# A change to a kernel

A Trainium2 kernel in raw Bass. Each change is traced through the code before it is run; then its result is given, and at the end why.

## The inputs

From the reference program:

~~~python
kernel_name = 'mk_sandwich_d1_jaxref_r4_adb6c4'
~~~

The reference program's inputs, by name, type and shape:

~~~text
L0_attn_hidden_states: float32 [4, 1024, 256]
L0_attn_attention_mask: float32 [4, 256]
L0_attn_rel_embeddings: float32 [128, 256]
L0_attn_Wq: float32 [256, 256]
L0_attn_bq: float32 [256]
L0_attn_Wk: float32 [256, 256]
L0_attn_bk: float32 [256]
L0_attn_Wv: float32 [256, 256]
L0_attn_bv: float32 [256]
L0_attn_Wo: float32 [256, 256]
L0_attn_bo: float32 [256]
L0_attn_ln_scale: float32 [256]
L0_attn_ln_bias: float32 [256]
L0_ffn_W1: float32 [8, 256, 1024]
L0_ffn_b1: float32 [8, 1024]
L0_ffn_W2: float32 [8, 1024, 256]
L0_ffn_b2: float32 [8, 256]
L0_ffn_Wr: float32 [256, 8]
L0_ffn_br: float32 [8]
~~~

## The kernel

This version passes the check below. Parts that the changes do not touch are left out, as marked.

~~~python
from contextlib import ExitStack
import numpy as np
import concourse.bass as bass
from concourse import mybir
from concourse.alu_op_type import AluOpType as ALU
F32 = mybir.dt.float32
BF16 = mybir.dt.bfloat16
I32 = mybir.dt.int32
U32 = mybir.dt.uint32
ACT = mybir.ActivationFunctionType
AX = mybir.AxisListType
P = 128
B, S, D = 4, 1024, 256
TOK = B * S
NT = TOK // P
H, DH = 16, 16
N = B * H
QT = S // P
SPAN = 64
NBUCKET = 2 * SPAN
MAX_REL = 128
SCALE = float(1.0 / np.sqrt(np.float32(DH * 3)))
E, HID = 8, 1024
ET = NT + E
W3 = 3 * P
BAND = 2 * P - 1
PARTS = 3
QPARTS = (0, 1, 0, 0, 1, 2)
KPARTS = (0, 1, 1, 2, 0, 0)
KROWS = len(QPARTS) * DH
XROWS = KROWS + 9
EPS, EPS_ATT = 1e-5, 1e-7
ROUND = float(1.5 * 2 ** 23)
# ... lines 34 to 69 left out
def build(nc, x, Wq, bq, Wk, bk, Wv, bv, Wo, bo, rel_emb, ln_s, ln_b, W1, b1, W2, b2, Wr, br,
          c_pick, c_masks, c_fold, c_side, c_steps, out):
    ctx = ExitStack()
    with ctx:
        def sem(name):
            return ctx.enter_context(nc.semaphore(name))
        def dram(name, shape, dt=F32):
            return nc.dram_tensor(name, shape, dt)
# ... lines 78 to 101 left out
def view(t, offset, dims):
    return bass.AP(tensor=t, offset=offset, ap=dims)
class Stages:
    def __init__(self, semaphore, *names):
        self.sem, self.names = semaphore, names
    def after(self, step, name):
        return step * len(self.names) + (self.names.index(name) + 2)
    def before(self, step):
        return step * len(self.names) + 1
def spread(nc, sem, Wk, bk, rel_emb, c_pick, c_masks, c_side, pick_d, skew_d, xs_d, posT_d):
    with ExitStack() as ctx:
        def sb(name, shape, dt=F32):
            return ctx.enter_context(nc.sbuf_tensor("s_" + name, shape, dt))
        def ps(name, shape):
            return ctx.enter_context(nc.psum_tensor("s_" + name, shape, F32))
# ... lines 117 to 136 left out
        def _(sp):
            loads = [(wk[:, :, :], Wk.rearrange("(k p) n -> p k n", p=P)),
                     (bk_row[:, :], bk.rearrange("(a n) -> a n", a=1)),
                     (pick[:, 0, :], c_pick[0, :, :]), (pick[:, 1, :], c_pick[1, :, :]),
                     (masks[:, :, :], c_masks), (side[:, :, :], c_side), (rel[:, :], rel_emb)]
            assert len(loads) == 7
            for dst, src in loads:
                sp.dma_start(dst, src, allow_slow_non_contiguous=True).then_inc(loaded, 16)
            sp.wait_ge(dve_made, 1)
            for i in range(2):
                for j in range(2):
                    for t in range(QT):
                        sp.dma_start(skew_d[i, j, t, :].rearrange("(p w) -> p w", p=P),
                                     zeros[:, :]).then_inc(stored, 16)
            with sp.Fori(0, ET) as t:
                sp.dma_start(xs_d[bass.ts(t, P), :], zeros[:, 0:D]).then_inc(stored, 16)
            sp.wait_ge(dve_made, 4)
            sp.wait_ge(act_made, 6)
            for b in range(B):
                for tab in range(2):
                    for n in range(PARTS):
                        sp.dma_start(pick_d[tab, n, b * D:(b + 1) * D, :].rearrange("(c p) v -> p c v", p=P),
                                     part[:, n, tab, :, :]).then_inc(stored, 16)
            sp.dma_start(posT_d[:, :], far_w[:, :, :, :].rearrange("p c s h -> p (c s h)")).then_inc(stored, 16)
            sp.wait_ge(stored, 16 * (4 * QT + ET + B * 2 * PARTS + 1))
        @block.tensor
        def _(pe):
            pe.wait_ge(loaded, 16 * 7)
            ident = masks[:, 4, :]
            for c in range(2):
                last = nc.tensor.transpose(relT_ps[:, c, :], rel[:, c * P:(c + 1) * P], ident)
            last.then_inc(pe_made, 1)
            pe.wait_ge(act_made, 1)
            for c in range(2):
                nc.tensor.matmul(pos_ps[:, :], relT[:, c, :], wk[:, c, :], start=(c == 0), stop=False)
            nc.tensor.matmul(pos_ps[:, :], masks[0:1, 3, :], bk_row[:, :], start=False, stop=True).then_inc(pe_made, 1)
            pe.wait_ge(act_made, 2)
            for c in range(2):
                nc.tensor.transpose(posT_ps[:, c, :], pos[:, c * P:(c + 1) * P], ident)
                for tab in range(2):
                    last = nc.tensor.matmul(pick_ps[:, tab, c, :], pos[:, c * P:(c + 1) * P], pick[:, tab, :],
                                            start=True, stop=True)
            last.then_inc(pe_made, 1)
        @block.scalar
        def _(act):
            act.wait_ge(pe_made, 1)
            nc.scalar.copy(relT[:, :, :], relT_ps[:, :, :]).then_inc(act_made, 1)
            act.wait_ge(pe_made, 2)
            nc.scalar.copy(pos[:, :], pos_ps[:, :]).then_inc(act_made, 1)
            act.wait_ge(pe_made, 3)
            nc.scalar.copy(posT[:, :, :], posT_ps[:, :, 0:P:P - 1]).then_inc(act_made, 1)
            for tab in range(2):
                last = nc.scalar.copy(pick32[:, tab, :, :], pick_ps[:, tab, :, :])
            last.then_inc(act_made, 1)
            act.wait_ge(act_made, 4)
            nc.scalar.copy(part[:, 0, :, :, :], pick32[:, :, :, :]).then_inc(act_made, 1)
            act.wait_ge(dve_made, 3)
            nc.scalar.copy(part[:, 1, :, :, :], rest[:, :, :, :]).then_inc(act_made, 1)
        @block.vector
        def _(dve):
            nc.vector.memset(zeros[:, :], 0.0).then_inc(dve_made, 1)
            dve.wait_ge(loaded, 16 * 7)
            dve.wait_ge(act_made, 3)
            for c in range(2):
                for s in range(2):
                    last = nc.vector.tensor_scalar(far_w[:, c, s, :], side[:, 0, :], posT[:, c, s:s + 1], None, ALU.mult)
            last.then_inc(dve_made, 1)
            dve.wait_ge(act_made, 5)
            nc.vector.tensor_tensor(rest[:, :, :, :], pick32[:, :, :, :], part[:, 0, :, :, :], ALU.subtract).then_inc(dve_made, 1)
            dve.wait_ge(act_made, 6)
            nc.vector.tensor_tensor(part[:, 2, :, :, :], rest[:, :, :, :], part[:, 1, :, :, :], ALU.subtract).then_inc(dve_made, 1)
def project(nc, sem, x, Wq, bq, Wk, bk, Wv, bv, c_masks, posT_d, xn_d, split_d, far_d, v_d):
    G = 512
    GT = G // P
    with ExitStack() as ctx:
        def sb(name, shape, dt=F32):
            return ctx.enter_context(nc.sbuf_tensor("p_" + name, shape, dt))
        def ps(name, shape):
            return ctx.enter_context(nc.psum_tensor("p_" + name, shape, F32))
# ... lines 216 to 238 left out
        STORES = 1 + 2 * 2 * PARTS + 2 * 2 * 2 * PARTS + H
        def hold(eng, semaphore, value):
            eng.wait_ge(semaphore, value)
            eng.sem_inc(held, 1)
        block = ctx.enter_context(nc.Block())
        @block.sync
        def _(sp):
# ... lines 246 to 256 left out
            with sp.Fori(0, B) as b:
                for g in range(2):
# ... lines 259 to 274 left out
                    for m in range(4):
                        for s in range(2):
                            for n in range(PARTS):
                                at = (((m // 2 * 2 + s) * N + m % 2 * 8) * PARTS + n) * S + g * G
                                sp.dma_start(view(far_d, b * (H * PARTS * S) + at, [[PARTS * S, 8], [1, G]]),
                                             far_part[s * 8:(s + 1) * 8, n, m, :]).then_inc(stored, 16)
                    hold(sp, stored, step * (16 * STORES) + 16 * STORES + 16)
        @block.vector
        def _(dve):
# ... lines 284 to 323 left out
        def _(act):
            act.sem_inc(act_s.sem, 1)
            with act.Fori(0, TOK // G) as step:
                s = act_s
                act.wait_ge(dve_s.sem, dve_s.after(step, "eps"))
                nc.scalar.activation(std[:, :], std[:, :], ACT.Sqrt).then_inc(s.sem, 1)
                act.wait_ge(pe_s.sem, pe_s.after(step, "turned"))
                nc.scalar.copy(xT[:, :, :], tr[:, :, :]).then_inc(s.sem, 1)
                act.wait_ge(dve_s.sem, dve_s.after(step, "qk"))
                nc.scalar.copy(part[:, 0, :, :], qk32[:, :, :]).then_inc(s.sem, 1)
                act.wait_ge(dve_s.sem, dve_s.after(step, "rest"))
                nc.scalar.copy(part[:, 1, :, :], rest[:, :, :]).then_inc(s.sem, 1)
                act.wait_ge(pe_s.sem, pe_s.after(step, "far"))
                nc.scalar.copy(far32[:, :, :], big[0:16, :, :]).then_inc(s.sem, 1)
                act.wait_ge(s.sem, s.after(step, "far32"))
                nc.scalar.copy(far_part[:, 0, :, :], far32[:, :, :]).then_inc(s.sem, 1)
                act.wait_ge(dve_s.sem, dve_s.after(step, "far_rest"))
                nc.scalar.copy(far_part[:, 1, :, :], far_rest[:, :, :]).then_inc(s.sem, 1)
        @block.tensor
        def _(pe):
            pe.sem_inc(pe_s.sem, 1)
            pe.wait_ge(loaded, 16 * 8)
            with pe.Fori(0, TOK // G) as step:
                s = pe_s
                pe.wait_ge(dve_s.sem, dve_s.after(step, "normal"))
                for t in range(GT):
                    for k in range(2):
                        last = nc.tensor.transpose(tr[:, k, t * P:(t + 1) * P], xn[:, t, k * P:(k + 1) * P], masks[:, 4, :])
                last.then_inc(s.sem, 1)
                pe.wait_ge(act_s.sem, act_s.after(step, "xT"))
                for m in range(4):
                    w = (wq, wk)[m // 2]
                    for k in range(2):
                        last = nc.tensor.matmul(big[:, m, :], w[:, k, m % 2 * P:(m % 2 + 1) * P], xT[:, k, :],
                                                start=(k == 0), stop=(k == 1))
                last.then_inc(s.sem, 1)
                for t in range(GT):
                    for k in range(2):
                        last = nc.tensor.matmul(v_ps[:, t, :], xT[:, k, t * P:(t + 1) * P], wv[:, k, :],
                                                start=(k == 0), stop=(k == 1))
                last.then_inc(s.sem, 1)
                pe.wait_ge(dve_s.sem, dve_s.after(step, "qk"))
                for m in range(4):
                    last = nc.tensor.matmul(big[0:16, m, :], far_w[:, m % 2, :], qk32[:, m, :], start=True, stop=True)
                last.then_inc(s.sem, 1)
def attend(nc, sem, c_masks, c_fold, split_d, far_d, v_d, pick_d, skew_d, ctx_d):
    SLOT = P * W3 + 2 * P
    HATS = 18
    BUFS = 4
    with ExitStack() as ctx:
        def sb(name, shape, dt=F32):
            return ctx.enter_context(nc.sbuf_tensor("t_" + name, shape, dt))
# ... lines 376 to 378 left out
        zeros = sb("zeros", [9, S], BF16)
        keys = [sb(f"keys{i}", [XROWS, S], BF16) for i in range(BUFS)]
        after = [sb(f"after{i}", [XROWS, S], BF16) for i in range(BUFS)]
        before = [sb(f"before{i}", [XROWS, S], BF16) for i in range(BUFS)]
        rows = [sb(f"rows{i}", [KROWS, 2, 2 * P], BF16) for i in range(BUFS)]
        vals = [sb(f"vals{i}", [P, QT, 32]) for i in range(2)]
        table = sb("table", [P, 2, 4, 2, 2 * P])
# ... lines 386 to 395 left out
        sumT = sb("sumT", [P, 4 * P])
        made = [sb(f"made{i}", [P, QT, DH]) for i in range(2)]
        scores_ps = [ctx.enter_context(nc.psum_tensor(f"t_scores{i}", [P, S], F32)) for i in range(2)]
        table_ps = ctx.enter_context(nc.psum_tensor("t_table_ps", [P, 2, 2 * P], F32))
        turn_ps = [ctx.enter_context(nc.psum_tensor(f"t_turn{i}", [P, 4, P], F32)) for i in range(2)]
        sum_ps = ctx.enter_context(nc.psum_tensor("t_sum_ps", [P, 4 * P], F32))
        held = sem("t_held")
        const_in, set_up, rows_set = sem("t_const_in"), sem("t_set_up"), sem("t_rows_set")
        hats_in = [sem(f"t_hats_in{q}") for q in range(BUFS)]
        vals_in = sem("t_vals_in")
        table_made, table_kept = sem("t_table_made"), sem("t_table_kept")
        side_kept, bend_made, bent_in = sem("t_side_kept"), sem("t_bend_made"), sem("t_bent_in")
        skew_out = sem("t_skew_out")
        skew_in = [[sem(f"t_skew_in{i}{h}") for h in range(2)] for i in range(2)]
        scored, seen, shifted, expd = (sem("t_scored"), sem("t_seen"),
                                               sem("t_shifted"), sem("t_expd"))
        turned = [sem("t_turned0"), sem("t_turned1")]
        kept = [sem("t_kept0"), sem("t_kept1")]
        summed, sum_kept, folded, inverted, ctx_made, ctx_out = (
            sem("t_summed"), sem("t_sum_kept"), sem("t_folded"), sem("t_inverted"), sem("t_ctx_made"),
            sem("t_ctx_out"))
        def hold(eng, semaphore, value):
            eng.wait_ge(semaphore, value)
            eng.sem_inc(held, 1)
        block = ctx.enter_context(nc.Block())
        def units(eng, unit):
            for q in range(BUFS):
                unit(0, q)
            with eng.Fori(1, N // BUFS - 1) as k:
                for q in range(BUFS):
                    unit(k, q)
            for q in range(BUFS):
                unit(N // BUFS - 1, q)
        def below(k, q, count):
            return isinstance(k, int) and BUFS * k + q < count
        def within(k, q):
            return not isinstance(k, int) or BUFS * k + q < N
        def window(t):
            lo, hi = max(t - 1, 0), min(t + 2, QT)
            return lo, hi, (lo - t + 1) * P, (hi - t + 1) * P
        @block.sync
        def _(sp):
            def load_unit(k, q, some):
                n, buf = k * BUFS + q, q % BUFS
                if some == 0 and not below(k, q, BUFS):
                    hold(sp, scored, n * 8 - 24)
                    hold(sp, table_made, n * 8 - 24)
                def stack(dst, tensor, at, part, wide, keys_side):
                    pairs = ((0, 1), (1, 2), (0, 0)) if keys_side else ((0, 1), (0, 0), (1, 2))
# ... lines 445 to 449 left out
                if some == 0:
                    stack(keys[buf], split_d, n * (DH * S) + PARTS * part, part, S, True)
                    stack(after[buf], split_d, n * (DH * S), part, S, False)
                    sp.dma_start(keys[buf][KROWS:KROWS + 6, :],
                                 view(far_d, n * (PARTS * S) + 2 * far, [[far, 2], [S, PARTS], [1, S]])
                                 ).then_inc(hats_in[buf], 16)
                else:
                    stack(before[buf], split_d, n * (DH * S), part, S, False)
                    sp.dma_start(after[buf][KROWS + 6:XROWS, :],
                                 view(far_d, n * (PARTS * S) + far, [[S, PARTS], [1, S]])).then_inc(hats_in[buf], 16)
# ... lines 460 to 464 left out
            def load_vals(k, q):
                n = k * BUFS + q
                if not below(k, q, 2):
                    hold(sp, summed, n * 2 - 2)
                sp.dma_start(vals[q % 2][:, :, 0:DH], view(v_d, n * (S * DH), [[DH, P], [P * DH, QT], [1, DH]])
                             ).then_inc(vals_in, 16)
            def skew_write(k, q, h):
                n, i = k * BUFS + q, q % 2
                hold(sp, table_kept, n * 8 + (4 * h + 4))
                if not below(k, q, 2):
                    hold(sp, skew_in[i][h], k * 64 + q // 2 * 32)
                for tab in range(2):
                    at = ((i * 2 + tab) * QT + 4 * h) * SLOT
                    sp.dma_start(view(skew_d, at + 1, [[W3, P], [SLOT, 4], [1, BAND]]),
                                 table[:, h, :, tab, 0:BAND]).then_inc(skew_out, 16)
            def skew_read(k, q, h):
                n, i = k * BUFS + q, q % 2
                if not below(k, q, 2):
                    hold(sp, scored, n * 8 - 8)
                    hold(sp, shifted, n * 8 - 8)
                hold(sp, skew_out, n * 64 + (h + 1) * 32)
                for tab in range(2):
                    at = ((i * 2 + tab) * QT + 4 * h) * SLOT
                    sp.dma_start(near[i][:, tab, 4 * h:4 * h + 4, :],
                                 view(skew_d, at, [[W3 - 1, P], [SLOT, 4], [1, W3]])).then_inc(skew_in[i][h], 16)
            def store(n, i):
                hold(sp, ctx_made, n * 2 + 2)
                sp.dma_start(view(ctx_d, n * (S * DH), [[DH, P], [P * DH, QT], [1, DH]]),
                             made[i][:, :, :]).then_inc(ctx_out, 16)
            sp.dma_start(masks[:, :, :], c_masks).then_inc(const_in, 16)
            sp.dma_start(fold[:, :], c_fold).then_inc(const_in, 16)
            hold(sp, set_up, 2)
            for i in range(BUFS):
                sp.dma_start(keys[i][KROWS + 6:XROWS, :], ones[0:3, :]).then_inc(rows_set, 16)
                sp.dma_start(after[i][KROWS:KROWS + 3, :], zeros[0:3, :]).then_inc(rows_set, 16)
                sp.dma_start(after[i][KROWS + 3:KROWS + 6, :], ones[0:3, :]).then_inc(rows_set, 16)
                sp.dma_start(before[i][KROWS:KROWS + 3, :], ones[0:3, :]).then_inc(rows_set, 16)
                sp.dma_start(before[i][KROWS + 3:KROWS + 6, :], zeros[0:3, :]).then_inc(rows_set, 16)
            for n in range(BUFS - 1):
                for some in range(2):
                    load_unit(0, n, some)
            load_vals(0, 0)
            for h in range(2):
                skew_write(0, 0, h)
                skew_read(0, 0, h)
            def unit(k, q):
                if within(k, q + 1):
                    skew_write(k, q + 1, 0)
                if within(k, q + 3):
                    load_unit(k, q + 3, 0)
                if within(k, q + 1):
                    skew_read(k, q + 1, 0)
                if within(k, q + 3):
                    load_unit(k, q + 3, 1)
                if within(k, q + 1):
                    load_vals(k, q + 1)
                if within(k, q + 1):
                    skew_write(k, q + 1, 1)
                if not below(k, q, 1):
                    store(k * BUFS + (q - 1), (q - 1) % 2)
                if within(k, q + 1):
                    skew_read(k, q + 1, 1)
            units(sp, unit)
            store(N - 1, 1)
            hold(sp, ctx_out, N * 16)
        @block.tensor
        def _(pe):
            ident = masks[:, 4, :]
            def make_table(k, q, u):
                n, buf = k * BUFS + q, q % BUFS
                if u == 0:
                    pe.wait_ge(hats_in[buf], k * (HATS * 16) + (q // BUFS + 1) * (HATS * 16))
                if not (below(k, q, 1) and u == 0):
                    pe.wait_ge(table_kept, n * 8 + u)
                nc.tensor.matmul(table_ps[:, 0, :], after[buf][0:KROWS, u * P:(u + 1) * P], rows[buf][:, 0, :],
                                 start=True, stop=False)
                nc.tensor.matmul(table_ps[:, 1, :], keys[buf][0:KROWS, u * P:(u + 1) * P], rows[buf][:, 1, :],
                                 start=False, stop=True).then_inc(table_made, 1)
            def score(n, buf, t, first):
                i = buf % 2
                if not (first and t < 2):
                    pe.wait_ge(expd, n * 8 + (t - 1))
                ps = scores_ps[t % 2]
                lo, hi, _, _ = window(t)
                edge = (t + 1) * P
                cuts = sorted({0, 512, S, edge})
                for a, z in zip(cuts[:-1], cuts[1:]):
                    q = after[buf] if z <= edge else before[buf]
                    more = any(j * P // 512 == a // 512 for j in range(lo, hi))
                    nc.tensor.matmul(ps[:, a:z], q[:, t * P:(t + 1) * P], keys[buf][:, a:z],
                                     start=a % 512 == 0, stop=z % 512 == 0 and not more)
                pe.wait_ge(bent_in, n * 2 + (1 if t < 3 else 2))
                for j in range(lo, hi):
                    final = nc.tensor.matmul(ps[:, j * P:(j + 1) * P],
                                             near[i][:, 1, j, (t - j + 1) * P:(t - j + 2) * P], ident,
                                             start=False, stop=(j == hi - 1 or (j + 1) * P == 512), is_transpose=True)
                final.then_inc(scored, 1)
            def turn(n, t, first):
                pe.wait_ge(expd, n * 8 + (t + 1))
                for h in range(2):
                    if not (first and t == 0):
                        pe.wait_ge(kept[h], n * 8 + t)
                    for j in range(4):
                        final = nc.tensor.transpose(turn_ps[h][:, j, :], probs[:, t % 2, (4 * h + j) * P:(4 * h + j + 1) * P], ident)
                    final.then_inc(turned[h], 1)
            def weigh(n, i, half, part, first):
                if part == 0:
                    if half == 0:
                        pe.wait_ge(vals_in, n * 16 + 16)
                    for h in range(2):
                        pe.wait_ge(kept[h], n * 8 + (4 * half + 4))
                    if not (first and half == 0):
                        pe.wait_ge(ctx_made, n * 2 + half)
                for j in range(4 * part, 4 * part + 4):
                    g = j % 4 * 32
                    final = nc.tensor.matmul(sum_ps[g:g + 32, :], vals[i][:, j, :], probsT[:, half, j, :],
                                             start=(part == 0), stop=(part == 1), skip_group_check=True)
                if part == 1:
                    final.then_inc(summed, 1)
            def add_groups(n, half):
                pe.wait_ge(sum_kept, n * 2 + (half + 1))
                for q in range(4):
                    final = nc.tensor.matmul(sum_ps[:, q * DH:(q + 1) * DH], sumT[:, q * P:(q + 1) * P], fold[:, :],
                                             start=True, stop=True)
                final.then_inc(folded, 1)
            pe.wait_ge(const_in, 32)
            pe.wait_ge(rows_set, 16 * 5 * BUFS)
            pe.wait_ge(set_up, 4)
            for j in range(QT + 4):
                make_table(0, j // QT, j % QT)
            def unit(k, q):
                n, i, first = k * BUFS + q, q % 2, below(k, q, 1)
                for t in range(QT):
                    score(n, q, t, first)
                    if t % 4 == 0 and not first:
                        add_groups(n - 1, t // 4)
                    if t >= 2:
                        turn(n, t - 2, first)
                    elif not first:
                        turn(n - 1, QT - 2 + t, False)
                    ahead = q + 1 + t // 4
                    if within(k, ahead):
                        make_table(k, ahead, (t + 4) % QT)
                    if t in (2, 3) and not first:
                        weigh(n - 1, 1 - i, 1, t - 2, False)
                    if t in (6, 7):
                        weigh(n, i, 0, t - 6, first)
            units(pe, unit)
            add_groups(N - 1, 0)
            for t in (QT - 2, QT - 1):
                turn(N - 1, t, False)
            for part in range(2):
                weigh(N - 1, 1, 1, part, False)
            add_groups(N - 1, 1)
        @block.vector
        def _(dve):
            def row_max(n, i, t, first):
                ps = scores_ps[t % 2]
                lo, hi, a, z = window(t)
                dve.wait_ge(bent_in, n * 2 + (1 if t < 4 else 2))
                dve.wait_ge(scored, n * 8 + (t + 1))
                many = 1
                for u, v in ((0, lo * P), (hi * P, S)):
                    if v > u:
                        nc.vector.tensor_reduce(most[:, t % 2, many:many + 1], ps[:, u:v], AX.X, ALU.max)
                        many += 1
                nc.vector.tensor_tensor_reduce(ps[:, lo * P:hi * P], ps[:, lo * P:hi * P], near[i][:, 0, t, a:z],
                                               1.0, -3.0e38, ALU.add, ALU.max, accum_out=most[:, t % 2, 0:1]
                                               ).then_inc(seen, 1)
                dve.wait_ge(seen, n * 8 + (t + 1))
                nc.vector.tensor_scalar(scaled[:, t % 2, 0:many], most[:, t % 2, 0:many], -SCALE, None, ALU.mult, ALU.min,
                                        accum_out=shift[:, t % 2:t % 2 + 1]).then_inc(shifted, 1)
            def keep(n, t, first):
                dve.wait_ge(turned[0], n * 8 + (t + 1))
                if not (first and t < 4):
                    dve.wait_ge(summed, n * 2 + (t // 4 - 1))
                nc.vector.tensor_copy(probsT[:, t // 4, 0:4, t % 4 * P:(t % 4 + 1) * P],
                                      turn_ps[0][:, :, :]).then_inc(kept[0], 1)
            def divide(n, i, half, early):
                nc.vector.reciprocal(inverse[:, half, :], total[:, i, half, :]).then_inc(inverted, 1)
                dve.wait_ge(inverted, n * 2 + (half + 1))
                dve.wait_ge(folded, n * 2 + (half + 1))
                if not early:
                    dve.wait_ge(ctx_out, n * 16 - 16)
                nc.vector.tensor_tensor(made[i][:, 4 * half:4 * half + 4, :],
                                        sum_ps[:, 0:4 * DH].rearrange("p (q d) -> p q d", q=4),
                                        inverse[:, half, :].unsqueeze(2).to_broadcast([P, 4, DH]),
                                        ALU.mult).then_inc(ctx_made, 1)
            nc.vector.memset(ones[:, :], 1.0).then_inc(set_up, 1)
            nc.vector.memset(zeros[:, :], 0.0).then_inc(set_up, 1)
            for i in range(2):
                nc.vector.memset(vals[i][:, :, DH:32], 0.0).then_inc(set_up, 1)
            def unit(k, q):
                n, i, first = k * BUFS + q, q % 2, below(k, q, 1)
                for t in range(QT):
                    row_max(n, i, t, first)
                    if t >= 2:
                        keep(n, t - 2, first)
                    elif not first:
                        keep(n - 1, QT - 2 + t, False)
                    if t % 4 == 0 and not first:
                        divide(n - 1, 1 - i, t // 4, below(k, q, 3))
            units(dve, unit)
            divide(N - 1, 1, 0, False)
            for t in (QT - 2, QT - 1):
                keep(N - 1, t, False)
            divide(N - 1, 1, 1, False)
        @block.scalar
        def _(act):
            def keep_table(k, q, u):
                n = k * BUFS + q
                act.wait_ge(table_made, n * 8 + (u + 1))
                if u % 4 == 0 and not below(k, q, 1):
                    h = u // 4
                    act.wait_ge(skew_out, (n * 2 + (h - 1)) * 32)
                    act.wait_ge(side_kept, n * 2 + (h - 1))
                nc.scalar.copy(table[:, u // 4, u % 4, :, :], table_ps[:, :, :]).then_inc(table_kept, 1)
            def exponent(n, t, i, early):
                act.wait_ge(shifted, n * 8 + (t + 1))
                if not (isinstance(n, int) and n == 0 and t < 2):
                    act.wait_ge(turned[1], n * 8 + (t - 1))
                if t % 4 == 0 and not early:
                    act.wait_ge(ctx_made, n * 2 + (t // 4 - 3))
                nc.scalar.activation(probs[:, t % 2, :], scores_ps[t % 2][:, :], ACT.Exp, bias=shift[:, t % 2:t % 2 + 1],
                                     scale=SCALE, accum_out=total[:, i, t // 4, t % 4:t % 4 + 1]).then_inc(expd, 1)
            def keep(n, t, first):
                act.wait_ge(turned[1], n * 8 + (t + 1))
                if not (first and t < 4):
                    act.wait_ge(summed, n * 2 + (t // 4 - 1))
                nc.scalar.copy(probsT[:, t // 4, 4:8, t % 4 * P:(t % 4 + 1) * P], turn_ps[1][:, :, :]).then_inc(kept[1], 1)
            def keep_sum(n, half, first):
                act.wait_ge(summed, n * 2 + (half + 1))
                if not (first and half == 0):
                    act.wait_ge(folded, n * 2 + half)
                nc.scalar.copy(sumT[:, :], sum_ps[:, :]).then_inc(sum_kept, 1)
            for j in range(QT + 4):
                keep_table(0, j // QT, j % QT)
            def unit(k, q):
                n, i, first = k * BUFS + q, q % 2, below(k, q, 1)
                for t in range(QT):
                    if t % 4 == 0 and not first:
                        keep_sum(n - 1, t // 4, below(k, q, 2))
                    if t >= 2:
                        keep(n, t - 2, first)
                    elif not first:
                        keep(n - 1, QT - 2 + t, False)
                    exponent(n, t, i, below(k, q, 2))
                    ahead = q + 1 + t // 4
                    if within(k, ahead):
                        keep_table(k, ahead, (t + 4) % QT)
            units(act, unit)
            keep_sum(N - 1, 0, False)
            for t in (QT - 2, QT - 1):
                keep(N - 1, t, False)
            keep_sum(N - 1, 1, False)
        @block.gpsimd
        def _(pool):
            def bend(k, q):
                n, i = k * BUFS + q, q % 2
                for h in range(2):
                    pool.wait_ge(table_kept, n * 8 + (4 * h + 4))
                    column = table[:, h, :, :, BAND]
                    nc.gpsimd.tensor_tensor(side[i][:, :, 4 * h:4 * h + 4].rearrange("p a t -> p t a"),
                                            column, masks[:, 3, 0:8].rearrange("p (t a) -> p t a", a=2),
                                            ALU.mult).then_inc(side_kept, 1)
                    pool.wait_ge(side_kept, n * 2 + (h + 1))
                    pool.wait_ge(skew_in[i][h], k * 64 + (q // 2 + 1) * 32)
                    pool.wait_ge(bent_in, n * 2 + h)
                    for tab in range(2):
                        nc.gpsimd.tensor_tensor(bent[:, :, :], masks[:, tab, :].unsqueeze(1).to_broadcast([P, 4, P]),
                                                side[i][:, tab, 4 * h:4 * h + 4].unsqueeze(2).to_broadcast([P, 4, P]),
                                                ALU.mult).then_inc(bend_made, 1)
                        pool.wait_ge(bend_made, n * 6 + (3 * h + 2 * tab + 1))
                        diag = near[i][:, tab, 4 * h:4 * h + 4, P:2 * P]
                        nc.gpsimd.tensor_tensor(diag, diag, bent[:, :, :], ALU.add
                                                ).then_inc((bend_made, bent_in)[tab], 1)
                        if tab == 0:
                            pool.wait_ge(bend_made, n * 6 + (3 * h + 2))
            pool.wait_ge(const_in, 32)
            bend(0, 0)
            def unit(k, q):
                if within(k, q + 1):
                    bend(k, q + 1)
            units(pool, unit)
def mix(nc, sem, x, xn_d, ctx_d, Wo, bo, ln_s, ln_b, Wr, br, c_masks, c_steps, x2_d, xf_d, sort_d, expert_d):
    with ExitStack() as ctx:
        def sb(name, shape, dt=F32):
            return ctx.enter_context(nc.sbuf_tensor("m_" + name, shape, dt))
        def ps(name, shape):
            return ctx.enter_context(nc.psum_tensor("m_" + name, shape, F32))
# ... lines 755 to 773 left out
        SORTED = 21
        sorting = sem("m_sorting")
        sorted_pe = sem("m_sorted_pe")
        def hold(eng, semaphore, value):
            eng.wait_ge(semaphore, value)
            eng.sem_inc(held, 1)
# ... lines 780 to 790 left out
        def _(sp):
            def row(src, n):
                return view(src.tensor, 0, [[0, P], [1, n]])
            loads = [(wo[:, :, :], Wo.rearrange("(k p) n -> p k n", p=P)),
                     (wr[:, :, :], Wr.rearrange("(k p) n -> p k n", p=P)),
                     (bo_b[:, :], row(bo, D)), (ls_b[:, :], row(ln_s, D)), (lb_b[:, :], row(ln_b, D)),
                     (br_b[:, :], row(br, E)), (masks[:, :, :], c_masks), (steps[:, :], c_steps)]
            assert len(loads) == 8
            sp.sem_inc(stored, 16)
            for dst, src in loads:
                sp.dma_start(dst, src, allow_slow_non_contiguous=True).then_inc(loaded, 16)
            with sp.Fori(0, B) as b:
                for q in range(QT):
                    step = b * QT + q
                    row0 = b * S + q * P
                    hold(sp, dve_s.sem, dve_s.before(step))
                    sp.dma_start(ctx_in[:, :, :], view(ctx_d, b * (H * S * DH) + q * P * DH,
                                                       [[DH, P], [S * DH, H], [1, DH]])).then_inc(tile_in, 16)
                    sp.dma_start(xt[:, :], view(x.tensor, row0 * D, [[D, P], [1, D]])).then_inc(tile_in, 16)
                    sp.dma_start(xn[:, :], view(xn_d, row0 * D, [[D, P], [1, D]])).then_inc(tile_in, 16)
                    hold(sp, dve_s.sem, dve_s.after(step, "out2"))
                    sp.dma_start(view(x2_d, row0 * D, [[D, P], [1, D]]), x2[:, :]).then_inc(stored, 16)
                    sp.dma_start(view(xf_d, row0 * D, [[D, P], [1, D]]), xf[:, :]).then_inc(stored, 16)
            hold(sp, sorting, SORTED)
            sp.dma_start(sort_d[:, :], place_i[:, :]).then_inc(stored, 16)
            sp.dma_start(expert_d[:, :], expert_i[0:1, :]).then_inc(stored, 16)
            hold(sp, stored, 16 * (2 * NT + 3))
        @block.vector
        def _(dve):
# ... lines 820 to 910 left out
        def _(act):
            act.sem_inc(act_s.sem, 1)
            with act.Fori(0, NT) as step:
                act.wait_ge(pe_s.sem, pe_s.after(step, "turned"))
                nc.scalar.copy(turned[:, :, :], turn_ps[:, 0:2, :]).then_inc(act_s.sem, 1)
                for i in range(3):
                    act.wait_ge(dve_s.sem, dve_s.after(step, f"var{i}"))
                    nc.scalar.activation(norms[i][3][:, :], norms[i][2][:, :], ACT.Sqrt).then_inc(act_s.sem, 1)
                act.wait_ge(pe_s.sem, pe_s.after(step, "xfT"))
                nc.scalar.copy(xfT[:, :, :], turn_ps[:, 2:4, :]).then_inc(act_s.sem, 1)
        @block.tensor
        def _(pe):
            pe.sem_inc(pe_s.sem, 1)
            pe.wait_ge(loaded, 16 * 8)
            ident = masks[:, 4, :]
            with pe.Fori(0, NT) as step:
                pe.wait_ge(tile_in, step * 48 + 48)
                pe.wait_ge(act_s.sem, act_s.before(step))
                for k in range(2):
                    last = nc.tensor.transpose(turn_ps[:, k, :], ctx_in[:, :, :].rearrange("p h d -> p (h d)")[:, k * P:(k + 1) * P], ident)
                last.then_inc(pe_s.sem, 1)
                pe.wait_ge(act_s.sem, act_s.after(step, "turned"))
                for k in range(2):
                    last = nc.tensor.matmul(out_ps[:, 0:D], turned[:, k, :], wo[:, k, :], start=(k == 0), stop=(k == 1))
                last.then_inc(pe_s.sem, 1)
                pe.wait_ge(dve_s.sem, dve_s.after(step, "out2"))
                for k in range(2):
                    last = nc.tensor.transpose(turn_ps[:, 2 + k, :], xf[:, k * P:(k + 1) * P], ident)
                last.then_inc(pe_s.sem, 1)
                pe.wait_ge(act_s.sem, act_s.after(step, "xfT"))
                for k in range(2):
                    last = nc.tensor.matmul(logit_ps[:, 0:E], xfT[:, k, :], wr[:, k, :], start=(k == 0), stop=(k == 1))
                last.then_inc(pe_s.sem, 1)
            pe.wait_ge(sorting, 1)
            hot2 = hot[:, :, :].rearrange("p t e -> p (t e)")
            nc.tensor.matmul(before_ps[:, 0:NT * E], masks[:, 2, :], hot2, start=True, stop=True)
            nc.tensor.matmul(count_ps[:, 0:NT * E], masks[:, 3, :], hot2, start=True, stop=True).then_inc(sorted_pe, 1)
def constant_rows(nc, sem, b1, W2, b2, total_d):
    KC = HID // P
    with ExitStack() as ctx:
        w2 = [ctx.enter_context(nc.sbuf_tensor(f"c_w2_{i}", [P, KC, D], F32)) for i in range(2)]
        b1_sb = ctx.enter_context(nc.sbuf_tensor("c_b1", [P, E, KC], F32))
        r1 = ctx.enter_context(nc.sbuf_tensor("c_r1", [P, E, KC], F32))
        b2_sb = ctx.enter_context(nc.sbuf_tensor("c_b2", [E, D], F32))
        ones = ctx.enter_context(nc.sbuf_tensor("c_ones", [E, 1], F32))
        row = ctx.enter_context(nc.sbuf_tensor("c_row", [1, D], F32))
        row_ps = ctx.enter_context(nc.psum_tensor("c_row_ps", [1, 512], F32))
        loaded, made, used, stored = sem("c_loaded"), sem("c_made"), sem("c_used"), sem("c_stored")
# ... lines 959 to 961 left out
        def _(sp):
            sp.dma_start(b1_sb[:, :, :], b1.rearrange("e (c p) -> p e c", p=P),
                         allow_slow_non_contiguous=True).then_inc(loaded, 16)
            sp.dma_start(b2_sb[:, :], b2).then_inc(loaded, 16)
            for e in range(E):
                if e >= 2:
                    sp.wait_ge(used, e - 1)
                sp.dma_start(w2[e % 2][:, :, :], W2[e, :, :].rearrange("(c p) n -> p c n", p=P)).then_inc(w2_in[e % 2], 16)
            sp.wait_ge(made, 3)
            sp.dma_start(total_d[:, :], row[:, :]).then_inc(stored, 16)
            sp.wait_ge(stored, 16)
        @block.vector
        def _(dve):
            nc.vector.memset(ones[:, :], 1.0).then_inc(made, 1)
            dve.wait_ge(loaded, 32)
            nc.vector.tensor_scalar_max(r1[:, :, :], b1_sb[:, :, :], 0.0).then_inc(made, 1)
            dve.wait_ge(used, E + 1)
            nc.vector.tensor_copy(row[:, :], row_ps[:, 0:D]).then_inc(made, 1)
        @block.tensor
        def _(pe):
            pe.wait_ge(made, 2)
            for e in range(E):
                pe.wait_ge(w2_in[e % 2], 16 * (e // 2 + 1))
                for c in range(KC):
                    last = nc.tensor.matmul(row_ps[:, 0:D], r1[:, e, c:c + 1], w2[e % 2][:, c, :],
                                            start=(e == 0 and c == 0), stop=False)
                last.then_inc(used, 1)
            nc.tensor.matmul(row_ps[:, 0:D], ones[:, :], b2_sb[:, :], start=False, stop=True).then_inc(used, 1)
def dispatch(nc, sem, xf_d, sort_d, xs_d):
    with ExitStack() as ctx:
        place = ctx.enter_context(nc.sbuf_tensor("d_place", [P, NT], I32))
        rows = [ctx.enter_context(nc.sbuf_tensor(f"d_rows{i}", [P, D], F32)) for i in range(4)]
# ... lines 994 to 997 left out
        def _(sp):
            sp.dma_start(place[:, :], sort_d[:, :]).then_inc(loaded, 16)
            for t in range(NT):
                if t >= 4:
                    sp.wait_ge(sent[t % 4], 16 * (t // 4))
                sp.dma_start(rows[t % 4][:, :], xf_d[t * P:(t + 1) * P, :]).then_inc(row_in[t % 4], 16)
        @block.gpsimd
        def _(pool):
            pool.wait_ge(loaded, 16)
            for t in range(NT):
                pool.wait_ge(row_in[t % 4], 16 * (t // 4 + 1))
                nc.gpsimd.indirect_dma_start(xs_d[:, :], bass.IndirectOffsetOnAxis(ap=place[:, t:t + 1], axis=0),
                                             rows[t % 4][:, :], None).then_inc(sent[t % 4], 16)
            for i in range(4):
                pool.wait_ge(sent[i], 16 * (NT // 4))
def experts(nc, sem, W1, b1, W2, c_masks, expert_d, total_d, xs_d, ys_d):
    KC = HID // P
    with ExitStack() as ctx:
        def sb(name, shape, dt=F32):
            return ctx.enter_context(nc.sbuf_tensor("e_" + name, shape, dt))
        def ps(name, shape):
            return ctx.enter_context(nc.psum_tensor("e_" + name, shape, F32))
# ... lines 1020 to 1036 left out
        turned, xT_made, hid_made, low_made, relu_made, out_made, ys_made = (
            sem("e_turned"), sem("e_xT"), sem("e_hid"), sem("e_low"), sem("e_relu"), sem("e_out"), sem("e_ys"))
        def hold(eng, semaphore, value):
            eng.wait_ge(semaphore, value)
            eng.sem_inc(held, 1)
# ... lines 1042 to 1049 left out
        def _(sp):
            sp.dma_start(masks[:, :, :], c_masks).then_inc(loaded, 16)
            sp.dma_start(total[:, :], total_d[:, :]).then_inc(loaded, 16)
            sp.dma_start(expert[:, :], expert_d[:, :]).then_inc(loaded, 16)
            hold(sp, loaded, 48)
            def load(s, k, i, first):
                if not first:
                    hold(sp, out_made, s - 1)
                e = sp.value_load(expert[0:1, bass.ds(s, 1)], min_val=0, max_val=E - 1)
                sp.dma_start(w1[i][:, :, :], view(W1.tensor, e * (D * HID), [[HID, P], [P * HID, 2], [1, HID]])).then_inc(tile_in[i], 16)
                sp.dma_start(w2[i][:, :, :], view(W2.tensor, e * (HID * D), [[D, P], [P * D, KC], [1, D]])).then_inc(tile_in[i], 16)
                sp.dma_start(bias[i][:, :], view(b1.tensor, e * HID, [[1, P], [P, KC]]),
                             allow_slow_non_contiguous=True).then_inc(tile_in[i], 16)
                sp.dma_start(xs[i][:, :], view(xs_d, s * (P * D), [[D, P], [1, D]])).then_inc(tile_in[i], 16)
            steps(sp, load)
        @block.scalar
        def _(act):
            def step(s, k, i, first):
                act.wait_ge(turned, s + 1)
                if not first:
                    act.wait_ge(hid_made, s - 1)
                nc.scalar.copy(xT[:, i, :, :], turn_ps[:, 2 * i:2 * i + 2, :]).then_inc(xT_made, 1)
                act.wait_ge(out_made, s + 1)
                if not first:
                    act.wait_ge(stored[i], k * 16)
                nc.scalar.copy(ys[:, i, :], out_ps[i][:, 0:D]).then_inc(ys_made, 1)
                act.wait_ge(ys_made, s + 1)
                act.dma_start(view(ys_d, s * (P * D), [[D, P], [1, D]]), ys[:, i, :]).then_inc(stored[i], 16)
            steps(act, step)
            for i in range(2):
                act.wait_ge(stored[i], 8 * ET)
        @block.vector
        def _(dve):
            def step(s, k, i, first):
                dve.wait_ge(tile_in[i], k * 64 + 64)
                if not first:
                    dve.wait_ge(relu_made, s - 1)
                nc.vector.tensor_scalar(off[:, i, :], bias[i][:, :], 0.0, -1.0, ALU.max, ALU.mult).then_inc(low_made, 1)
                nc.vector.tensor_scalar(low[:, i, :], bias[i][:, :], 0.0, None, ALU.min).then_inc(low_made, 1)
                dve.wait_ge(low_made, s * 2 + 2)
                dve.wait_ge(hid_made, s + 1)
                if not first:
                    dve.wait_ge(out_made, s - 1)
                for c in range(KC):
                    last = nc.vector.tensor_scalar(hid[:, i, c, :], hid_ps[i][:, c, :], low[:, i, c:c + 1],
                                                   off[:, i, c:c + 1], ALU.add, ALU.max)
                last.then_inc(relu_made, 1)
            steps(dve, step)
        @block.tensor
        def _(pe):
            pe.wait_ge(loaded, 48)
            def step(s, k, i, first):
                pe.wait_ge(tile_in[i], k * 64 + 64)
                if not first:
                    pe.wait_ge(xT_made, s - 1)
                for f in range(2):
                    last = nc.tensor.transpose(turn_ps[:, 2 * i + f, :], xs[i][:, f * P:(f + 1) * P], masks[:, 4, :])
                last.then_inc(turned, 1)
                pe.wait_ge(xT_made, s + 1)
                if not first:
                    pe.wait_ge(relu_made, s - 1)
                for c in range(KC):
                    for f in range(2):
                        last = nc.tensor.matmul(hid_ps[i][:, c, :], w1[i][:, f, c * P:(c + 1) * P], xT[:, i, f, :],
                                                start=(f == 0), stop=(f == 1))
                last.then_inc(hid_made, 1)
                pe.wait_ge(relu_made, s + 1)
                if not first:
                    pe.wait_ge(ys_made, s - 1)
                for c in range(KC):
                    nc.tensor.matmul(out_ps[i][:, 0:D], hid[:, i, c, :], w2[i][:, c, :], start=(c == 0), stop=False)
                nc.tensor.matmul(out_ps[i][:, 0:D], masks[0:1, 3, :], total[:, :], start=False, stop=True).then_inc(out_made, 1)
            steps(pe, step)
def finish(nc, sem, x2_d, sort_d, ys_d, out):
    with ExitStack() as ctx:
        def sb(name, shape, dt=F32):
            return ctx.enter_context(nc.sbuf_tensor("f_" + name, shape, dt))
        NB = 4
# ... lines 1128 to 1137 left out
        def _(sp):
            sp.dma_start(place[:, :], sort_d[:, :]).then_inc(loaded, 16)
            for t in range(NT):
                if t >= NB:
                    sp.wait_ge(dve_s.sem, dve_s.before(t - NB + 1))
                sp.dma_start(x2[:, t % NB, :], x2_d[t * P:(t + 1) * P, :]).then_inc(x2_in[t % NB], 16)
        @block.gpsimd
        def _(pool):
            pool.wait_ge(loaded, 16)
            for t in range(NT):
                if t >= NB:
                    pool.wait_ge(dve_s.sem, dve_s.before(t - NB + 1))
                nc.gpsimd.indirect_dma_start(y[:, t % NB, :], None, ys_d[:, :],
                                             bass.IndirectOffsetOnAxis(ap=place[:, t:t + 1], axis=0)).then_inc(y_in[t % NB], 16)
        @block.vector
        def _(dve):
            dve.sem_inc(dve_s.sem, 1)
            s = dve_s
            for t in range(NT):
                i = t % NB
                dve.wait_ge(y_in[i], 16 * (t // NB + 1))
                nc.vector.bn_stats(stats[:, i, :], y[:, i, :]).then_inc(s.sem, 1)
                dve.wait_ge(s.sem, s.after(t, "stats"))
                nc.vector.bn_aggr(mv[:, i, :], stats[:, i, :]).then_inc(s.sem, 1)
                dve.wait_ge(s.sem, s.after(t, "mv"))
                nc.vector.tensor_scalar_add(var[:, i, :], mv[:, i, 1:2], EPS).then_inc(s.sem, 1)
                dve.wait_ge(rooted, t + 1)
                nc.vector.reciprocal(inv[:, i, :], root[:, i, :]).then_inc(s.sem, 1)
                dve.wait_ge(s.sem, s.after(t, "inv"))
                if t >= NB:
                    dve.wait_ge(stored[i], 16 * (t // NB))
                nc.vector.tensor_scalar(z[:, i, :], y[:, i, :], mv[:, i, 0:1], inv[:, i, :], ALU.subtract, ALU.mult
                                        ).then_inc(s.sem, 1)
                dve.wait_ge(s.sem, s.after(t, "normal"))
                dve.wait_ge(x2_in[i], 16 * (t // NB + 1))
                nc.vector.tensor_tensor(z[:, i, :], z[:, i, :], x2[:, i, :], ALU.add).then_inc(s.sem, 1)
        @block.scalar
        def _(act):
            for t in range(NT):
                i = t % NB
                act.wait_ge(dve_s.sem, dve_s.after(t, "var"))
                nc.scalar.activation(root[:, i, :], var[:, i, :], ACT.Sqrt).then_inc(rooted, 1)
                act.wait_ge(dve_s.sem, dve_s.after(t, "sum"))
                act.dma_start(out[t * P:(t + 1) * P, :], z[:, i, :]).then_inc(stored[i], 16)
            for i in range(NB):
                act.wait_ge(stored[i], 16 * (NT // NB))
_INS = ['hidden_states', 'Wq', 'bq', 'Wk', 'bk', 'Wv', 'bv', 'Wo', 'bo', 'rel_embeddings', 'ln_scale', 'ln_bias']
_FFN = ['W1', 'b1', 'W2', 'b2', 'Wr', 'br']
def kernel(**inputs):
# ... lines 1187 to 1193 left out
    for name, value in (given | constants()).items():
# ... lines 1195 to 1198 left out
        args.append(nc.dram_tensor(f"in_{name}_dram", a.shape, _mybir.dt.from_np(a.dtype), kind="ExternalInput").ap())
    args.append(nc.dram_tensor("out_0_dram", (TOK, D), F32, kind="ExternalOutput").ap())
# ... lines 1201 to 1204 left out
~~~

## The check

Each version is built for the chip and then run in the instruction-level simulator with its race detector on. The run must end, and the outputs must be finite and agree with the reference within bounds. A version can fail by a data race, a semaphore race, a deadlock, NaN or inf, wrong values, a read of memory that it has not written, or a refusal by the build. The simulator fills memory that was never written with NaN and refuses most reads of bytes that still belong to an earlier tile.

## Change 1, to the kernel above

~~~diff
--- before.py
+++ after.py
@@ -520,10 +520,10 @@
                     load_vals(k, q + 1)
                 if within(k, q + 1):
                     skew_write(k, q + 1, 1)
+                if within(k, q + 1):
+                    skew_read(k, q + 1, 1)
                 if not below(k, q, 1):
                     store(k * BUFS + (q - 1), (q - 1) % 2)
-                if within(k, q + 1):
-                    skew_read(k, q + 1, 1)
             units(sp, unit)
             store(N - 1, 1)
             hold(sp, ctx_out, N * 16)
@@ -596,7 +596,7 @@
                 n, i, first = k * BUFS + q, q % 2, below(k, q, 1)
                 for t in range(QT):
                     score(n, q, t, first)
-                    if t % 4 == 0 and not first:
+                    if t % 4 == 1 and not first:
                         add_groups(n - 1, t // 4)
                     if t >= 2:
                         turn(n, t - 2, first)
@@ -610,9 +610,9 @@
                     if t in (6, 7):
                         weigh(n, i, 0, t - 6, first)
             units(pe, unit)
+            turn(N - 1, QT - 2, False)
             add_groups(N - 1, 0)
-            for t in (QT - 2, QT - 1):
-                turn(N - 1, t, False)
+            turn(N - 1, QT - 1, False)
             for part in range(2):
                 weigh(N - 1, 1, 1, part, False)
             add_groups(N - 1, 1)
@@ -662,12 +662,12 @@
                         keep(n, t - 2, first)
                     elif not first:
                         keep(n - 1, QT - 2 + t, False)
-                    if t % 4 == 0 and not first:
+                    if t % 4 == 1 and not first:
                         divide(n - 1, 1 - i, t // 4, below(k, q, 3))
             units(dve, unit)
+            keep(N - 1, QT - 2, False)
             divide(N - 1, 1, 0, False)
-            for t in (QT - 2, QT - 1):
-                keep(N - 1, t, False)
+            keep(N - 1, QT - 1, False)
             divide(N - 1, 1, 1, False)
         @block.scalar
         def _(act):
@@ -702,20 +702,20 @@
             def unit(k, q):
                 n, i, first = k * BUFS + q, q % 2, below(k, q, 1)
                 for t in range(QT):
-                    if t % 4 == 0 and not first:
-                        keep_sum(n - 1, t // 4, below(k, q, 2))
                     if t >= 2:
                         keep(n, t - 2, first)
                     elif not first:
                         keep(n - 1, QT - 2 + t, False)
+                    if t % 4 == 0 and not first:
+                        keep_sum(n - 1, t // 4, below(k, q, 2))
                     exponent(n, t, i, below(k, q, 2))
                     ahead = q + 1 + t // 4
                     if within(k, ahead):
                         keep_table(k, ahead, (t + 4) % QT)
             units(act, unit)
+            keep(N - 1, QT - 2, False)
             keep_sum(N - 1, 0, False)
-            for t in (QT - 2, QT - 1):
-                keep(N - 1, t, False)
+            keep(N - 1, QT - 1, False)
             keep_sum(N - 1, 1, False)
         @block.gpsimd
         def _(pool):
~~~

### Trace

1. The hunks in order, all inside `attend`.
   - SP `unit`: `skew_read(k, q + 1, 1)` moves ahead of `store(n-1)`. It touches `near`, `skew_d`, `skew_in`, `skew_out`, `made`, `ctx_made` and `ctx_out`.
   - PE `unit`: `add_groups(n - 1, t // 4)` moves from t = 0, 4 to t = 1, 5. It touches `sum_ps`, `sumT`, `sum_kept`, `folded`.
   - PE tail: turn 6, add 0, turn 7.
   - DVE `unit`: `divide` moves to t = 1, 5; its tail becomes keep 6, divide 0, keep 7, divide 1.
   - ACT `unit`: `keep_sum` stays at t = 0, 4 but follows `keep`; its tail is keep 6, keep_sum 0, keep 7, keep_sum 1.

2. Indices. `t // 4` gives 0 at t=1 and 1 at t=5, so the halves are unchanged. Unit 0 has `first` true, so nothing runs there. With n=1, `add_groups(0,0)` waits for `sum_kept` 1 and `divide(0,0)` for `folded` 1. Each half still runs once per unit, and every producer counts 2 per unit. The counts close.

3. SP: does the earlier `skew_read(n+1,1)` overwrite `near` still in use? It writes `near[(n+1)%2][:, :, 4:8]`, last used in unit n-1. It holds `scored` at (n+1)*8-8 = 8n and `shifted` at 8n. `scored` 8n means PE finished every transpose read of unit n-1. `shifted` 8n follows `seen`, so the DVE reads of `near` are over too. Pool's writes in `bend(n-1,1)` precede `bent_in`, which `score` waits on. The wait on `ctx_made` that formerly stood in front was not needed for these bytes.

4. Does the read see the skewed data in DRAM? `hold(sp, skew_out, n * 64 + (h + 1) * 32)` with unit 5, h=1 gives 384, exactly 12 writes of 32: every write issued so far. There is no mixed count, because each `skew_write` is followed by a hold for the full total before the next one is issued: write 0, read 0, write 1, read 1. ACT's wait `(n * 2 + (h - 1)) * 32` therefore keeps a unique set of increments. `skew_in[i][h]` is still held in `skew_write` two units later.

5. Does moving the store starve `ctx_out`? Store(n-1) waits for `ctx_made` 2n, from `divide(n-1,1)` at DVE unit n, t=5. `divide(n-1,0)` waits for `ctx_out` (n-1)*16-16 = 16(n-2), that is stores 0 to n-3. Store(n-3) is issued at the end of SP unit n-2, which needs DVE only up to unit n-2, t=5. The read now in front of the store waits on `scored`, `shifted` and `skew_out`, none of which needs that store. No cycle.

   Could another store's increments meet the wait? Store(n-2) can be in flight beside store(n-3), and the DMA section of the Trainium skill warns that an in-flight pair on one semaphore can mix counts. The waits that permit store(n-2), `ctx_made` 2n-2 through `divide(n-2,1)`, are the same lines as before, as are the value and the queue. The diff keeps the stores in their order and only puts a different DMA, on different semaphores, between them. No new increment reaches that wait. This is left as a small residue.

6. PE, ACT and DVE around t=0 and 1, middle unit n=5.
   - PE t=0: `score(5,0)` needs `expd` 39; `turn(4,6)` needs `expd` 39 and `kept` 38, both made in unit 4.
   - ACT t=0: `keep(4,6)` needs `turned[1]` 39 from that turn. PE no longer has `add_groups` before the turn; had it stayed there, ACT's new order would block on it. Next `keep_sum(4,0)` needs `summed` 9 (`weigh(4,0)`, PE unit 4, t=7) and `folded` 8 (PE unit 4, t=5).
   - `exponent(5,0)` needs `shifted` 41 from DVE `row_max(5,0)`, and `turned[1]` 39.
   - PE t=0 ends with `make_table(6,4)`, needing `table_kept` 52 from unit 4, t=7.
   - PE t=1: `score(5,1)` needs `expd` 40; `add_groups(4,0)` needs `sum_kept` 9, given; `turn(4,7)` needs `kept` 39 on both engines, from their t=0.
   - DVE t=1: `row_max(5,1)`, `keep(4,7)` on `turned[0]` 40, then `divide(4,0)` on `folded` 9.
   
   All run.

7. t=2 and 3. `weigh(4, half 1, part 0)` waits for `kept` 40 and `ctx_made` 9, made by `divide(4,0)` at DVE t=1. DVE reaches that divide without anything from PE t=2. At t=3 part 1 gives `summed` 10.

8. t=4 to 6. Does ACT's `keep(5,2)` before `keep_sum(4,1)` close a loop? It needs `turned[1]` 43, from PE `turn(5,2)` at t=4. That turn follows `score(5,4)` (needs `expd` 43, `bent_in` 12) and has no `add_groups` before it. `keep_sum(4,1)` then has `summed` 10 and `folded` 9. PE t=5: `add_groups(4,1)` has `sum_kept` 10, and `turn(5,3)` needs `kept` 43 from t=4. DVE t=5 divides on `folded` 10, giving `ctx_made` 10. PE t=6 `weigh(5,0,0)` waits for `kept` 44 and `ctx_made` 10. `divide` sits before `row_max(5,6)`, whose `score(5,6)` PE issues ahead of that weigh, so the order agrees.

9. Contents and collisions of `sum_ps`, one bank. The PSUM section of the Trainium skill states that two engines on one bank and quadrant at once are an error. The sequence is weigh, `summed`, ACT copy, `sum_kept`, `add_groups`, `folded`, DVE read, `ctx_made`, weigh. Each link is a printed wait and none was removed. `start=True` in `add_groups` clears bits only after ACT has copied the sums, and the next `weigh` waits for DVE.

10. Is `total` complete at `divide`, which has no wait on `expd`? Half 1 is read at t=5, after `keep(n-1,7)`, whose `turned[0]` follows PE's wait on `expd` 8n. Reuse: `exponent` at t=0 waits for `ctx_made` 2n-3 = `divide(n-2,0)`, and at t=4 for 2n-2 = `divide(n-2,1)`; both belong to unit n-1. `inverse` is rewritten only by DVE itself, after later waits on `folded`.

11. Early `keep` waits. `keep(n,4)` at t=6 needs `summed` 2n, from PE t=3. `keep(n-1,6)` and `keep(n-1,7)` need 2n-2, long past. `load_vals(n+1)` needs `summed` 2n, untouched.

12. Tail, N=64. PE `turn(63,6)` needs `expd` 511 and `kept` 510. ACT and DVE keep 6; ACT `keep_sum(63,0)` gives `sum_kept` 127; PE `add_groups(63,0)` gives `folded` 127; DVE `divide(63,0)` gives `ctx_made` 127. PE `turn(63,7)` has `kept` 511. Both engines keep 7, and `weigh` has `kept` 512 and `ctx_made` 127. Then `summed` 128, `sum_kept` 128, `folded` 128, `ctx_made` 128, and `store(63)` goes. The final divide reads `total` half 1 after `keep(63,7)`. Every engine lists the steps in the same order.

13. Left out: the middle of `load_unit` and of `stack`; the diff does not move those calls against one another.

14. Weighing. No wait is removed, and the three compute engines shift consistently. The riskiest new access is the earlier write of `near` by `skew_read`, closed by `hold(sp, shifted, n * 8 - 8)` together with the hold on `scored`. The most plausible deadlock, ACT's `keep` ahead of `keep_sum`, closes because `turn` now precedes `add_groups` at t=0 and t=4. The forecast is a pass.

Verdict before the run: it passes the check (chance of passing: 94 in 100).

### Result

The version failed with a semaphore race.

~~~text
SemaphoreRace: DVE (I-5865) waits for semaphore $144 t_ctx_out >= 992, which can be met by SP (I-2032) (incremented it to 992) and also by SP (I-2035) (incremented it to 1008): on hardware the wait may pass after either.
~~~

## Trying a fix

DVE waits for `ctx_out` 992 = 63*16-16 in `divide` of n = 63, counting stores 0 to 61. SP's 992 is store(61), its 1008 store(62). Store(62) needs `ctx_made` 126; `divide(62,1)` had waited only for 976. Formerly `skew_read(63,1)` followed store(61): its completion, queued behind the store, reached Pool, `bent_in` 128, `row_max(63,4)`, `divide(62,1)` and store(62). The change puts that read first, and SP unit 63 has no other DMA before store(62). Earlier units still put `skew_write(n+2,0)` and a hold on it between stores, so only this pair is open. Store(62) must follow store(61)'s completion; a hold on 992 directly before it supplies that and keeps the new order.

~~~diff
--- before.py
+++ after.py
@@ -523,4 +523,6 @@
                 if within(k, q + 1):
                     skew_read(k, q + 1, 1)
+                if not within(k, q + 1):
+                    hold(sp, ctx_out, (k * BUFS + q - 1) * 16)
                 if not below(k, q, 1):
                     store(k * BUFS + (q - 1), (q - 1) % 2)
~~~

The hold is emitted only for k = 15, q = 3, with 62*16 = 992. Exactly 62 stores have been issued then, so it has one set of increments and cannot deadlock. Store(62) then follows every increment that either DVE wait counts. Store(63) follows `divide(63,1)` and its wait. The remaining risk is one more `held` increment, or a fault in the moved compute steps that this one hid; both look small. Chance of passing: 90 in 100.

The patched version passed the check.

The pass bears out that ordering store(62) behind store(61)'s completion removes the fault; the patched version was not run on a chip. The patch cures the fault and keeps Change 1's order. It gives up the overlap of these two stores. Earlier pairs still rest on the queued `skew_write` and its hold rather than on a wait for the store. A like hold before the second store of each such pair would make that explicit, but no run tested it.

## Why change 1 failed

The rule that applies to these DMA increments is that an increment which a wait does not count must be ordered after that wait, or after the increments that it counts. Before Change 1 the last in-unit pair met the second condition only through the awaited completion of `skew_read(63, 1)`, which is likely what the checker credited; no wait named the older store.

The Trainium skill's DMA section says that in-flight DMAs sharing a semaphore can pass a wait early. A chip could therefore overwrite `made[1]` while `store(61)` still reads it, though a whole unit usually separates them.

The trace in hindsight. Step 5 met the hazard and dropped it: "No new increment reaches that wait. This is left as a small residue." It took the same value, line and store order to mean the same protection. It said that the diff "only puts a different DMA, on different semaphores, between them". That is false for the last in-unit pair, where the move takes one out and puts nothing there. The step did not ask whether that DMA's completion had stood for the older store's.

The printed code shows it: `skew_read` stood behind `store`, `bend` waits on `skew_in[i][h]`, and at n = 63 every `within` in SP's `unit` is false.

Step 12 ran the tail without counting `ctx_out` for `divide(63, …)`. Step 14's "No wait is removed" is true of the lines, but a completion chain was removed. Step 3's reading of `near` stands.

To carry over. When a DMA is moved past another on one queue, check whether the later one's awaited completion was what vouched for the earlier one, and recount any cumulative semaphore shared by successive stores in the last trip, where the other DMAs drop out.
